# One graph network layer with scalar and vector tensor products

A Trainium2 kernel in raw Bass, and a series of changes to it. Each change is traced through the code, then its result is given.

The kernel runs in three blocks of engine programs. The first stages node features, weights and edge records; the second gathers rows of `h_dram` by indirect DMA, forms edge products on the vector and scalar engines, and sums them per node with one-hot matmuls into `gp` and then `G`. The third walks 25 blocks of `B` nodes with two slots in most buffers. For each block the tensor and scalar engines turn `G` into `a_sb`, three engines form pair products in `pairsT` and `pairs`, and 40 chunk matmuls against `W0` accumulate in `psO`, while `prod` and `vsum` carry the vector part and `finish` adds `hx_sb`. Counting semaphores, most of them in `u` and some raised in advance at the start, order the engines and free the slots.

## The inputs

The reference program's inputs, by name, type and shape:

~~~text
x: float32 [3125, 160]
src: int32 [50000]
dst: int32 [50000]
edge_attr_4: float32 [50000, 4]
node_vec1: float32 [3125, 1]
L0_gnn_wm000: float32 [64, 1, 64]
L0_gnn_wm011: float32 [64, 1, 32]
L0_gnn_wm101: float32 [32, 1, 32]
L0_gnn_wm110: float32 [32, 1, 64]
L0_gnn_lm0: float32 [64, 64]
L0_gnn_lm1: float32 [32, 32]
L0_gnn_wu000: float32 [64, 64, 64]
L0_gnn_wu011: float32 [64, 32, 32]
L0_gnn_wu101: float32 [32, 64, 32]
L0_gnn_wu110: float32 [32, 32, 64]
L0_gnn_lu0: float32 [64, 64]
L0_gnn_lu1: float32 [32, 32]
~~~

## The kernel

This version passes the check below. Parts that the changes do not touch are left out, as marked.

~~~python
from contextlib import ExitStack
import numpy as np
import concourse.bass as bass
from concourse import mybir
def gnn_layer(nc, x, src, dst, edge_attr, wm000, wm011, wm101, wm110, lm0, lm1,
              wu000, wu011, wu101, wu110, lu0, lu1, out):
    f32, i32 = mybir.dt.float32, mybir.dt.int32
    ALU, ACT, AX = mybir.AluOpType, mybir.ActivationFunctionType, mybir.AxisListType
    N, D = x.shape
    E = src.shape[0]
    M0, M1 = lm0.shape[0], lm1.shape[0]
    V = 3 * M1
    P = 128
    NB = 25
    B = N // NB
    assert B * NB == N and B <= P and M0 + V == D
    EC = -(-E // P)
    TAIL = E - (P - 1) * EC
    assert 0 < TAIL <= EC
    SC = 17
    NSC = EC // SC
    assert NSC * SC == EC
    REC = 6
    GT = 2
    GE = GT * P
    NG = (E - NB) // GE + NB
    NSLOT = 8
    NPART = 4
    AHEAD = 3
    NT = NG * GT
    DUMP = P * NT
    NPAD = P * EC - E
    GH, GD, GR, GV = 0, D, 2 * D, 2 * D + 3 * M0
    GW = GV + M1
    HALF = GW // 2
    NCH = -(-GW // P)
    GREST = GW - (NCH - 1) * P
    MAGIC = 12582912.0
    FAN_M = M0 + M1
    FAN0 = M0 * M0 + M1 * M1
    FAN1 = 2 * M0 * M1
    C3 = 1.0 / np.sqrt(3.0)
    C0 = M0 * M0 // P
    C1 = M1 * M1 // P
    NC = C0 + C1
    TQ = 4
    HC = 16
    VA = M0 - 2 * HC
    NTC = NC - HC
    NQ = NTC // TQ
    assert 2 * M0 == P and NQ * TQ == NTC
    h_dram = nc.dram_tensor("h_dram", (N, D), f32, kind="Internal").ap()
    t011_dram = nc.dram_tensor("t011_dram", (NB, B, M1 * M1), f32, kind="Internal").ap()
    h0t_dram = nc.dram_tensor("h0t_dram", (NB, M0, B), f32, kind="Internal").ap()
    rec_dram = nc.dram_tensor("rec_dram", (P * NT + NPAD, REC), f32, kind="Internal").ap()
    ctx = ExitStack()
    with ctx:
        def sb(name, shape, dt=f32):
            return ctx.enter_context(nc.sbuf_tensor(name, shape, dt))
        def sem(name):
            return ctx.enter_context(nc.semaphore(name))
        hx_sb = sb("hx_sb", [B, NB, D])
        G = sb("G", [P, NB, 2, HALF])
        ident = sb("ident", [P, P])
        Wm = sb("Wm", [P, NCH, D])
        W0 = sb("W0", [P, NC, M0])
        W101 = sb("W101", [M0, M1, M1])
        gblk_i = sb("gblk_i", [P, NG], i32)
# ... lines 69 to 77 left out
        EARLY = 3 * SC
        HB = (NB + 1) // 2
        assert (NB + 1) * EARLY <= HB * EC
        ZB = -(-NT * REC // GW)
        early = ExitStack()
        def eb(name, shape, dt=f32):
            return early.enter_context(nc.sbuf_tensor(name, shape, dt))
# ... lines 85 to 109 left out
        big = early.enter_context(nc.sbuf_tensor("one_hot_blocks", [P, NB + 1, EC], f32))
        scan = early.enter_context(nc.sbuf_tensor("running_places", [P, HB, EC], f32))
        tst = scan[0:B, :, :].rearrange("p b t -> p (b t)")[:, 0:M1 * M1]
        cps_bank = early.enter_context(nc.psum_tensor("count_prefix", [P, 512], f32))
        cps = cps_bank[:, 0:2 * (NB + 1)].rearrange("p (i b) -> p i b", i=2)
        psH = early.enter_context(nc.psum_tensor("psH", [P, 512], f32))
        psL = early.enter_context(nc.psum_tensor("psL", [P, 512], f32))
        psT0 = early.enter_context(nc.psum_tensor("psT0", [P, 2, 512], f32))
        with early, nc.Block() as block:
            @block.sync
            def _(sp):
# ... lines 121 to 128 left out
                sp.dma_start(ea[P - 1:P, 0:TAIL, :], edge_attr[(P - 1) * EC:E, :].rearrange("(p t) c -> p t c", p=1)
                             ).then_inc(s["attrs_loaded"], 16)
                sp.dma_start(hx_sb[:, :, :], x.rearrange("(b p) f -> p b f", p=B)).then_inc(s["nodes_loaded"], 16)
                sp.wait_ge(s["consts_made"], 1)
                sp.dma_start(rec_dram[0:P * NT, :].rearrange("(p t) c -> p (t c)", p=P),
# ... lines 134 to 137 left out
                def rows(r0, n, c0, w):
                    done = 0
                    while done < n:
                        c, p = divmod(r0 + done, P)
                        m = min(n - done, P - p)
                        sp.dma_start(Wm[p:p + m, c, c0:c0 + w.shape[1]], w[done:done + m, :]).then_inc(wl, 16)
                        done += m
                        loads.append(1)
# ... lines 146 to 154 left out
                for i in range(2):
                    sp.dma_start(W0[i * M0:(i + 1) * M0, 0:HC, :],
                                 wu000[i * HC:(i + 1) * HC].rearrange("u v w -> v u w")).then_inc(wl, 16)
                sp.dma_start(W0[:, HC:C0, :],
                             wu000[2 * HC:M0].rearrange("u v w -> (u v) w").rearrange("(c p) w -> p c w", p=P)
# ... lines 160 to 180 left out
            def _(pool):
                pool.memset(src_i[96:P, TAIL:EC], N).then_inc(s["edge_memset"], 1)
                pool.memset(dst_i[96:P, TAIL:EC], 0).then_inc(s["edge_memset"], 1)
                pool.memset(ea[96:P, TAIL:EC, :], 0.0).then_inc(s["edge_memset"], 1)
                pool.wait_ge(s["edge_memset"], 3)
                pool.memset(G[:, 0:ZB, :, :], 0.0).then_inc(s["consts_made"], 1)
                pool.memset(ones[:, :], 1.0).then_inc(s["consts_made"], 1)
                pool.memset(lower[:, :], 0.0).then_inc(s["consts_made"], 1)
                pool.memset(ident[:, :], 0.0).then_inc(s["consts_made"], 1)
                pool.wait_ge(s["consts_made"], 4)
                pool.affine_select(out=lower[:, :], in_=lower[:, :], compare_op=ALU.is_ge, fill=1.0,
                                   base=0, pattern=[[-1, P]], channel_multiplier=1).then_inc(s["consts_made"], 1)
                pool.affine_select(out=ident[:, :], in_=ident[:, :], compare_op=ALU.not_equal, fill=1.0,
                                   base=0, pattern=[[-1, P]], channel_multiplier=1).then_inc(s["consts_made"], 1)
                pool.iota(gidx[:, :], pattern=[[1, NG]], base=0, channel_multiplier=0,
                          allow_small_or_imprecise_dtypes=True).then_inc(s["consts_made"], 1)
                pool.wait_ge(s["consts_made"], 7)
                pool.memset(Wm[:, :, :], 0.0).then_inc(s["weights_zeroed"], 1)
                pool.memset(L1[:, :], 0.0).then_inc(s["weights_zeroed"], 1)
                pool.memset(G[:, ZB:NB, :, :], 0.0).then_inc(s["G_zeroed"], 1)
                pool.wait_ge(s["zero_sent"], 16)
                def step(t, slot):
                    pool.wait_ge(s[f"staged{slot}"], 4 * (t // 2 + 1))
                    for j in range(SC):
                        pool.indirect_dma_start(rec_dram, bass.IndirectOffsetOnAxis(ap=stage_row[:, slot, j:j + 1], axis=0),
                                                stage[:, slot, j, :], None).then_inc(s[f"scattered{slot}"], 16)
                with pool.Fori(0, NSC // 2) as i:
                    for slot in range(2):
                        pool.wait_ge(s[f"staged{slot}"], 4 * i + 4)
                        pool.sem_inc(s["scatters_begun"], 1)
                        for j in range(SC):
                            pool.indirect_dma_start(
                                rec_dram, bass.IndirectOffsetOnAxis(ap=stage_row[:, slot, j:j + 1], axis=0),
                                stage[:, slot, j, :], None).then_inc(s[f"scattered{slot}"], 16)
                for t in range(NSC // 2 * 2, NSC):
                    step(t, t % 2)
                pool.wait_ge(s["scattered0"], 16 * SC * ((NSC + 1) // 2))
                pool.wait_ge(s["scattered1"], 16 * SC * (NSC // 2))
            @block.scalar
            def _(act):
                act.wait_ge(s["attrs_loaded"], 32)
                act.wait_ge(s["edges_loaded"], 64)
                act.wait_ge(s["rows_ready"], 1)
                def step(c0, slot, value):
                    act.wait_ge(s[f"scattered{slot}"], value) if value is not None else None
                    cols = bass.ds(c0, SC)
                    act.activation(stage_row[:, slot, :], row_f[:, cols], ACT.Copy).then_inc(s[f"staged{slot}"], 1)
                    act.activation(stage[:, slot, :, 0], local[:, cols], ACT.Copy).then_inc(s[f"staged{slot}"], 1)
                    act.activation(stage[:, slot, :, 1].bitcast(i32), dst_i[:, cols], ACT.Copy
                                   ).then_inc(s[f"staged{slot}"], 1)
                    act.activation(stage[:, slot, :, 2:6], ea[:, cols, :], ACT.Copy).then_inc(s[f"staged{slot}"], 1)
                step(0, 0, None)
                step(SC, 1, None)
                step(2 * SC, 0, 16 * SC)
                act.wait_ge(s["rows_ready"], 2)
                step(3 * SC, 1, 16 * SC)
                act.wait_ge(s["var_ready"], 1)
                act.activation(mv[:, 3, :], mv[:, 1, :], ACT.Sqrt).then_inc(s["std_ready"], 1)
                act.wait_ge(s["weights_loaded"], 16 * n_weights[0])
                ws = s["weights_scaled"]
                n_scaled.append(0)
                def scaled(ap, c):
                    n_scaled[0] += 1
                    act.activation(ap, ap, ACT.Copy, scale=float(c)).then_inc(ws, 1)
                def scaled_rows(r0, n, c0, w, c):
                    done = 0
                    while done < n:
                        q, p = divmod(r0 + done, P)
                        m = min(n - done, P - p, P if p == 0 else 2 * M1 if p == 2 * M1 else M1)
                        scaled(Wm[p:p + m, q, c0:c0 + w], c)
                        done += m
                scaled_rows(GH, M0, 0, M0, 1 / np.sqrt(M0))
                scaled_rows(GD, M0, 0, M0, 1 / np.sqrt(FAN_M))
                scaled_rows(GV, M1, 0, M0, C3 / np.sqrt(FAN_M))
                for k in range(3):
                    scaled_rows(GH + M0 + k * M1, M1, M0 + k * M1, M1, 1 / np.sqrt(M1))
                    scaled_rows(GD + M0 + k * M1, M1, M0 + k * M1, M1, 1 / np.sqrt(FAN_M))
                    scaled_rows(GR + k * M0, M0, M0 + k * M1, M1, 1 / np.sqrt(FAN_M))
                scaled(W0[:, 0:C0, :], 1 / np.sqrt(FAN0))
                scaled(W0[:, C0:NC, :], C3 / np.sqrt(FAN0))
                scaled(W011[:, :, :], 1 / np.sqrt(FAN1))
                scaled(W101[:, :, :], 1 / np.sqrt(FAN1))
                scaled(L0[:, :], 1 / np.sqrt(M0))
                scaled(L1[:, :], 1 / np.sqrt(M1))
                with act.Fori(2, NSC // 2) as i:
                    for slot in range(2):
                        step(i * (2 * SC) + slot * SC, slot, i * (16 * SC))
                for t in range(NSC // 2 * 2, NSC):
                    step(t * SC, t % 2, 16 * SC * (t // 2))
            @block.tensor
            def _(pe):
                pe.wait_ge(s["consts_made"], 7)
                pe.wait_ge(s["counts_ready"], 1)
                pe.matmul(cps[:, 0, :], lower[:, :], cnt[:, :], start=True, stop=True)
                pe.matmul(cps[:, 1, :], ones[:, :], cnt[:, :], start=True, stop=True).then_inc(s["prefix_ready"], 1)
                pe.wait_ge(s["weights_scaled"], n_scaled[0])
                idn = ident[0:B, 0:B]
                with pe.Fori(0, NB) as b:
                    pe.wait_ge(hp["h_staged"], b + 1)
                    pe.transpose(psH[0:V, B:2 * B], hst[:, M0:D], idn)
                    pe.transpose(psH[0:M0, 0:B], hst[:, 0:M0], idn).then_inc(hp["h_transposed"], 1)
                    pe.wait_ge(hp["h_copied"], 2 * b + 2)
                    pe.wait_ge(hp["T011_staged"], b + 1)
                    for i in range(2):
                        last = pe.matmul(psT0[0:B, i, :], h0T[:, :],
                                         W011[:, i * 16:(i + 1) * 16, :].rearrange("p v w -> p (v w)"),
                                         start=True, stop=True)
                    last.then_inc(hp["T011_ready"], 1)
                    pe.wait_ge(hp["linear_added"], 2 * b + 2)
                    pe.matmul(psL[0:B, M0:D], h1T[:, :], L1[:, :], start=True, stop=True)
                    pe.matmul(psL[0:B, 0:M0], h0T[:, :], L0[:, :], start=True, stop=True
                              ).then_inc(hp["linear_ready"], 1)
            @block.vector
            def _(dve):
                n = [0]
                def link(ins):
                    n[0] += 1
                    ins.then_inc(s["v"], 1)
                    dve.wait_ge(s["v"], n[0])
# ... lines 300 to 358 left out
                def each(a):
                    return a.unsqueeze(2).broadcast_to([B, NB, D])
# ... lines 361 to 383 left out
                with dve.Fori(0, NB) as b:
                    at = bass.ds(b, 1)
                    dve.tensor_copy(hst[:, None, :], h_sb[:, at, :]).then_inc(hp["h_staged"], 1)
                    dve.wait_ge(hp["h_transposed"], b + 1)
                    dve.wait_ge(hp["h0T_stored"], b * 16 + 16)
# ... lines 389 to 400 left out
        rec = sums.enter_context(nc.sbuf_tensor("rec", [P, NSLOT, GT, REC], f32))
        Z = sums.enter_context(nc.sbuf_tensor("Z", [P, NSLOT, GT, GW], f32))
        O = sums.enter_context(nc.sbuf_tensor("O", [P, NSLOT, GT, B], f32))
        rv = sums.enter_context(nc.sbuf_tensor("rv", [P, 2, GT, 3, M1], f32))
        nodes = sums.enter_context(nc.sbuf_tensor("node_numbers", [P, B], f32))
        gp = sums.enter_context(nc.psum_tensor("G_part", [P, NPART, 2, 512], f32))
# ... lines 407 to 411 left out
        LOOPS, LEFT = divmod(NG, NSLOT)
        assert LEFT >= AHEAD and NSLOT % NPART == 0
        rec_rows = rec_dram[0:P * NT, :].rearrange("(p t) c -> p t c", p=P)
        def groups(eng, body):
            with eng.Fori(0, LOOPS) as i:
                for slot in range(NSLOT):
                    body(i * NSLOT + slot, i, slot)
            for slot in range(LEFT):
                body(LOOPS * NSLOT + slot, LOOPS, slot)
        with sums, nc.Block() as block:
            @block.sync
            def _(sp):
                def load(g, turn, slot):
                    sp.wait_ge(q["G_part_ready"], g + 1)
                    sp.dma_start(rec[:, slot, :, :], rec_rows[:, bass.ds(g * GT, GT), :]).then_inc(rec_in[slot], 16)
                groups(sp, load)
            @block.gpsimd
            def _(pool):
                pool.iota(nodes[:, :], pattern=[[1, B]], base=1, channel_multiplier=0,
                          allow_small_or_imprecise_dtypes=True).then_inc(q["numbers_made"], 1)
                def gather(g, turn, slot):
                    pool.wait_ge(q["G_part_ready"], g + 1)
                    pool.wait_ge(rec_in[slot], turn * 16 + 16)
                    pool.sem_inc(q["gathers_begun"], 1)
                    for j in range(GT):
                        pool.indirect_dma_start(
                            Z[:, slot, j, 0:D], None, h_dram,
                            bass.IndirectOffsetOnAxis(ap=rec[:, slot, j, 1:2].bitcast(i32), axis=0)
                        ).then_inc(gathered[slot], 16)
                groups(pool, gather)
            @block.scalar
            def _(act):
                def scale_rows(g, turn, slot):
                    act.wait_ge(gathered[slot], turn * (16 * GT) + 16 * GT)
                    for j in range(GT):
                        act.activation(Z[:, slot, j, GD:GD + D], Z[:, slot, j, GH:GH + D], ACT.Copy,
                                       scale=rec[:, slot, j, 5:6]).then_inc(q["edge_products"], 1)
                        for k in range(1, 3):
                            lo = GR + k * M0
                            act.activation(Z[:, slot, j, lo:lo + M0], Z[:, slot, j, GH:GH + M0], ACT.Copy,
                                           scale=rec[:, slot, j, 2 + k:3 + k]).then_inc(q["edge_products"], 1)
                groups(act, scale_rows)
            @block.tensor
            def _(pe):
                pe.sem_inc(q["G_part_ready"], NSLOT)
                def product(g, turn, slot):
                    pe.wait_ge(q["products"], 3 * g + 3)
                    pe.wait_ge(q["edge_products"], 3 * GT * g + 3 * GT)
                    pe.wait_ge(q["G_added"], g + 1)
                    for j in range(GT):
                        for i in range(2):
                            last = pe.matmul(gp[0:B, slot % NPART, i, 0:HALF], O[:, slot, j, :],
                                             Z[:, slot, j, i * HALF:(i + 1) * HALF], start=j == 0, stop=j == GT - 1)
                    last.then_inc(q["G_part_ready"], 1)
                groups(pe, product)
            @block.vector
            def _(dve):
                dve.sem_inc(q["G_added"], NPART)
                dve.wait_ge(q["numbers_made"], 1)
                def add(g, slot, at):
                    dve.wait_ge(q["G_part_ready"], g + 1 + NSLOT)
                    dve.wait_ge(q["G_added"], g + NPART)
                    dve.tensor_tensor(G[0:B, bass.ds(at, 1), :, :], G[0:B, bass.ds(at, 1), :, :],
                                      gp[0:B, slot % NPART:slot % NPART + 1, :, 0:HALF], ALU.add).then_inc(q["G_added"], 1)
                def products(g, turn, slot):
                    c = rec[:, slot, :, :]
                    zs = Z[:, slot, :, :]
                    h = slot % 2
                    dve.wait_ge(rec_in[slot], turn * 16 + 16)
                    dve.wait_ge(q["G_part_ready"], g + 1)
                    dve.tensor_tensor(O[:, slot, :, :], nodes[:, None, :].broadcast_to([P, GT, B]),
                                      c[:, :, 0:1].broadcast_to([P, GT, B]), ALU.is_equal).then_inc(q["products"], 1)
                    dve.wait_ge(gathered[slot], turn * (16 * GT) + 16 * GT)
                    dve.tensor_tensor(rv[:, h, :, :, :], zs[:, :, M0:D].rearrange("p j (k u) -> p j k u", k=3),
                                      c[:, :, 2:5].unsqueeze(3).broadcast_to([P, GT, 3, M1]), ALU.mult
                                      ).then_inc(q["rv_step"], 1)
                    dve.tensor_tensor(zs[:, :, GR:GR + M0], zs[:, :, 0:M0], c[:, :, 2:3].broadcast_to([P, GT, M0]),
                                      ALU.mult).then_inc(q["products"], 1)
                    dve.wait_ge(q["rv_step"], g + 1)
                    dve.tensor_reduce(zs[:, :, GV:GW], rv[:, h, :, :, :].rearrange("p j k u -> p j u k"), AX.X, ALU.add
                                      ).then_inc(q["products"], 1)
                def block_numbers(g0, n):
                    return nc.values_load_multi_w_load_instructions(
                        gblk_i[0:1, bass.ds(g0, n)], engines=[mybir.EngineType.DVE], min_val=0, max_val=NB - 1)[1]
                for g in range(AHEAD):
                    products(g, 0, g)
                with dve.Fori(0, LOOPS) as i:
                    at = block_numbers(i * NSLOT, NSLOT)
                    for slot in range(NSLOT):
                        g = i * NSLOT + slot
                        products(g + AHEAD, i + (slot + AHEAD) // NSLOT, (slot + AHEAD) % NSLOT)
                        add(g, slot, at[slot])
                at = block_numbers(LOOPS * NSLOT, LEFT)
                for slot in range(LEFT):
                    if slot + AHEAD < LEFT:
                        products(LOOPS * NSLOT + slot + AHEAD, LOOPS, slot + AHEAD)
                    add(LOOPS * NSLOT + slot, slot, at[slot])
        up = ExitStack()
        def ub(name, shape):
            return up.enter_context(nc.sbuf_tensor(name, shape, f32))
        Gs = ub("Gs", [B, 2, GW])
        hs = ub("hs", [B, 2, D])
        GT_ = ub("GT", [P, 2, NCH, B])
        a_sb = ub("agg", [B, 2, D])
        a00 = ub("a00", [B, 2, 2, M0])
        a0T = ub("a0T", [P, 2, B])
        hb = ub("hb", [P, HC, B])
        pairsT = ub("pairsT", [P, 2, HC, B])
        t011 = ub("t011", [B, 2, M1, M1])
        pairs = ub("pairs", [B, 2, NTC * P])
        q3 = ub("q3", [B, 3, M1 * M1])
        PT = ub("PT", [P, 2, TQ, B])
        prod = ub("prod", [B, 3, 2, M1, M1])
        vsum = ub("vsum", [B, 2, 3, M1])
        res = ub("res", [B, 2, D])
        psA = up.enter_context(nc.psum_tensor("psA", [P, 2, 512], f32))
        psO = up.enter_context(nc.psum_tensor("psO", [P, 2, 512], f32))
        psT = up.enter_context(nc.psum_tensor("psT", [P, 2, 512], f32))
        psP = up.enter_context(nc.psum_tensor("psP", [P, 2, 512], f32))
        u = {n: sem(n) for n in (
            "block_staged", "preparing", "prepared", "T101_ready", "T101_used", "products_by_vector",
            "products_by_pool", "vsum_ready", "pairs_by_vector", "pairs_by_pool", "pairs_by_scalar", "pool_step",
            "chunks_transposed", "chunks_copied", "chunks_summed", "res_ready", "res_stored",
            "hb_in", "loads_begun")}
        NPREP = 5
        out_v = out.rearrange("(b p) f -> p b f", p=B)
        PREP_AT = (0, 1, 2)
        T_AT = 3
        KP = 2
        stored = [sem("stored0"), sem("stored1")]
        t011_in = [sem("t011_in0"), sem("t011_in1")]
        hs_in = [sem("hs_in0"), sem("hs_in1")]
        def pipelined(eng, step):
            loops = (NB - 2) // 2
            with eng.Fori(0, loops) as i:
                for slot in range(2):
                    step(i * 2 + slot, slot, i * 2 + slot + 1)
            for b in range(2 * loops, NB):
                step(b, b % 2, b + 1 if b + 1 < NB else None)
        def pairs_free(b):
            return 1 if isinstance(b, int) and b == 0 else b * NQ - NQ + 2
        def vectors(a, slot):
            return a[:, slot, M0:D].rearrange("p (k u) -> p k u", k=3)
        with up, nc.Block() as block:
            @block.scalar
            def _(act):
                act.sem_inc(u["chunks_copied"], 2)
                act.sem_inc(u["prepared"], 1)
                def stage(b, slot):
                    act.activation(Gs[:, slot, :], G[0:B, bass.ds(b, 1), :, :].rearrange("p b i f -> p (b i f)"),
                                   ACT.Copy).then_inc(u["block_staged"], 1)
                def prepare(b, slot, part):
                    act.wait_ge(u["preparing"], 3 * b + 1 + part)
                    def copy(dst, of):
                        act.activation(dst, of, ACT.Copy).then_inc(u["prepared"], 1)
                    if part == 0:
                        copy(GT_[:, slot, 0:4, :], psA[:, 0, 0:4 * B].rearrange("p (c n) -> p c n", c=4))
                        copy(GT_[0:GREST, slot, 4, :], psA[0:GREST, 1, 0:B])
                    elif part == 1:
                        copy(a_sb[:, slot, :], psA[0:B, 0, 0:D])
                        copy(a00[:, slot, :, :], psA[0:B, 0, None, 0:M0].broadcast_to([B, 2, M0]))
                    else:
                        copy(a0T[:, slot, :], psA[:, 1, 0:B])
                def pair(b, slot, r):
                    row = 2 * HC + r
                    act.activation(pairs[:, slot, r * M0:(r + 1) * M0], a_sb[:, slot, 0:M0], ACT.Copy,
                                   scale=hs[:, slot, row:row + 1]).then_inc(u["pairs_by_scalar"], 1)
                def all_pairs(b, slot, rows):
                    act.wait_ge(u["prepared"], NPREP * b + 4)
                    act.wait_ge(hs_in[slot], (b - slot) * 8 + 16)
                    for r in rows:
                        pair(b, slot, r)
                def step(b, slot, nxt):
                    for c in range(NQ):
                        act.wait_ge(u["chunks_transposed"], b * NQ + c + 1)
                        act.wait_ge(u["chunks_summed"], b * NQ + c + 1)
                        act.activation(PT[:, c % 2, :, :], psP[:, c % 2, 0:TQ * B].rearrange("p (c n) -> p c n", c=TQ),
                                       ACT.Copy).then_inc(u["chunks_copied"], 1)
                        if nxt is not None:
                            if c in PREP_AT:
                                prepare(nxt, 1 - slot, PREP_AT.index(c))
                            if c > 0:
                                all_pairs(nxt, 1 - slot, range(VA * (c - 1) // (NQ - 1), VA * c // (NQ - 1)))
                    if not isinstance(b, int) or b + 2 < NB:
                        stage(b + 2, slot)
                stage(0, 0)
                for part in range(3):
                    prepare(0, 0, part)
                all_pairs(0, 0, range(VA))
                stage(1, 1)
                pipelined(act, step)
            @block.tensor
            def _(pe):
                pe.sem_inc(u["chunks_summed"], 2)
                idn = ident[0:B, 0:B]
                def prepare(b, slot, part):
                    if part == 0:
                        pe.wait_ge(u["block_staged"], b + 1)
                        pe.wait_ge(u["prepared"], NPREP * b + 1)
                        for c in range(4):
                            pe.transpose(psA[:, 0, c * B:(c + 1) * B], Gs[:, slot, c * P:(c + 1) * P], idn)
                        last = pe.transpose(psA[0:GREST, 1, 0:B], Gs[:, slot, 4 * P:GW], idn)
                    elif part == 1:
                        pe.wait_ge(u["prepared"], NPREP * b + 3)
                        for c in range(NCH):
                            k = P if c < NCH - 1 else GREST
                            last = pe.matmul(psA[0:B, 0, 0:D], GT_[0:k, slot, c, :], Wm[0:k, c, :],
                                             start=c == 0, stop=c == NCH - 1)
                    else:
                        pe.wait_ge(u["prepared"], NPREP * b + 5)
                        last = pe.transpose(psA[:, 1, 0:B], a00[:, slot, :, :].rearrange("p i v -> p (i v)"), idn)
                    last.then_inc(u["preparing"], 1)
                def first_products(b, slot):
                    pe.wait_ge(u["T101_used"], b + 1)
                    pe.wait_ge(u["prepared"], NPREP * b + 6)
                    for i in range(2):
                        last = pe.matmul(psT[0:B, i, :], a0T[0:M0, slot, :],
                                         W101[:, i * 16:(i + 1) * 16, :].rearrange("p u w -> p (u w)"),
                                         start=True, stop=True)
                    last.then_inc(u["T101_ready"], 1)
                def step(b, slot, nxt):
                    pe.wait_ge(u["pairs_by_vector"], b + 1)
                    pe.wait_ge(u["pairs_by_scalar"], VA * b + VA)
                    pe.wait_ge(u["pairs_by_pool"], b + 2)
                    pe.wait_ge(u["res_ready"], 2 * b + 1)
                    for c in range(NQ + 1):
                        if c < NQ:
                            pe.wait_ge(u["chunks_copied"], b * NQ + c + 1)
                            for m in range(TQ):
                                ch = c * TQ + m
                                last = pe.transpose(psP[:, c % 2, m * B:(m + 1) * B],
                                                    pairs[:, slot, ch * P:(ch + 1) * P], idn)
                            last.then_inc(u["chunks_transposed"], 1)
                        if nxt is not None and c in PREP_AT:
                            prepare(nxt, 1 - slot, PREP_AT.index(c))
                        if nxt is not None and c == T_AT:
                            first_products(nxt, 1 - slot)
                        for ch in range(HC * c // (NQ + 1), HC * (c + 1) // (NQ + 1)):
                            pe.matmul(psO[0:B, slot, 0:M0], pairsT[:, slot, ch, :], W0[:, ch, :],
                                      start=ch == 0, stop=False)
                        if c > 0:
                            pe.wait_ge(u["chunks_copied"], b * NQ + c + 2)
                            for m in range(TQ):
                                ch = (c - 1) * TQ + m
                                last = pe.matmul(psO[0:B, slot, 0:M0], PT[:, (c - 1) % 2, m, :], W0[:, HC + ch, :],
                                                 start=False, stop=ch == NTC - 1)
                            last.then_inc(u["chunks_summed"], 1)
                for part in range(3):
                    prepare(0, 0, part)
                first_products(0, 0)
                pipelined(pe, step)
            @block.gpsimd
            def _(pool):
                pool.sem_inc(u["pairs_by_pool"], 1)
                def make_pairs(b, slot):
                    pool.wait_ge(u["prepared"], NPREP * b + 4)
                    pool.wait_ge(hs_in[slot], (b - slot) * 8 + 16)
                    pool.wait_ge(u["chunks_summed"], pairs_free(b))
                    pool.wait_ge(u["pairs_by_pool"], b + 1)
                    a, h = a_sb[:, slot, :], hs[:, slot, :]
                    for k in range(3):
                        lo = M0 + k * M1
                        pool.tensor_tensor(q3[:, k, :].rearrange("p (u v) -> p u v", v=M1),
                                           h[:, lo:lo + M1].unsqueeze(2).broadcast_to([B, M1, M1]),
                                           a[:, None, lo:lo + M1].broadcast_to([B, M1, M1]), ALU.mult
                                           ).then_inc(u["pool_step"], 1)
                    pool.wait_ge(u["pool_step"], 4 * b + 3)
                    pool.tensor_tensor(q3[:, 0, :], q3[:, 0, :], q3[:, 1, :], ALU.add).then_inc(u["pool_step"], 1)
                    pool.wait_ge(u["pool_step"], 4 * b + 4)
                    pool.tensor_tensor(pairs[:, slot, VA * M0:NTC * P], q3[:, 0, :], q3[:, 2, :], ALU.add
                                       ).then_inc(u["pairs_by_pool"], 1)
                def products(b, slot):
                    pool.wait_ge(t011_in[slot], (b - slot) * 8 + 16)
                    pool.wait_ge(u["vsum_ready"], b + 1)
                    pool.tensor_tensor(prod[:, 0:KP, 0, :, :], t011[:, slot, None, :, :].broadcast_to([B, KP, M1, M1]),
                                       vectors(a_sb, slot)[:, 0:KP, :].unsqueeze(3).broadcast_to([B, KP, M1, M1]),
                                       ALU.mult).then_inc(u["products_by_pool"], 1)
                def step(b, slot, nxt):
                    products(b, slot)
                    if nxt is not None:
                        make_pairs(nxt, 1 - slot)
                make_pairs(0, 0)
                pipelined(pool, step)
            @block.vector
            def _(dve):
                dve.sem_inc(u["T101_used"], 1)
                dve.sem_inc(u["res_ready"], 4)
                dve.sem_inc(u["vsum_ready"], 1)
                def make_pairs(b, slot):
                    dve.wait_ge(u["prepared"], NPREP * b + 6)
                    dve.wait_ge(u["hb_in"], b * 32 + 32)
                    dve.wait_ge(u["chunks_summed"], pairs_free(b))
                    dve.tensor_tensor(pairsT[:, slot, :, :], hb[:, :, :], a0T[:, slot, None, :].broadcast_to([P, HC, B]),
                                      ALU.mult).then_inc(u["pairs_by_vector"], 1)
                def second_products(b, slot):
                    dve.wait_ge(u["T101_ready"], b + 1)
                    dve.wait_ge(hs_in[slot], (b - slot) * 8 + 16)
                    dve.wait_ge(u["vsum_ready"], b + 1)
                    dve.tensor_tensor(
                        prod[:, :, 1, :, :],
                        psT[0:B, :, :].rearrange("p i (c w) -> p (i c) w", w=M1)[:, None, :, :].broadcast_to([B, 3, M1, M1]),
                        vectors(hs, slot).unsqueeze(3).broadcast_to([B, 3, M1, M1]), ALU.mult
                    ).then_inc(u["T101_used"], 1)
                    dve.wait_ge(t011_in[slot], (b - slot) * 8 + 16)
                    dve.tensor_tensor(prod[:, KP:3, 0, :, :], t011[:, slot, None, :, :].broadcast_to([B, 3 - KP, M1, M1]),
                                      vectors(a_sb, slot)[:, KP:3, :].unsqueeze(3).broadcast_to([B, 3 - KP, M1, M1]),
                                      ALU.mult).then_inc(u["products_by_vector"], 1)
                def vector_sums(b, slot):
                    dve.wait_ge(u["T101_used"], b + 2)
                    dve.wait_ge(u["products_by_vector"], b + 1)
                    dve.wait_ge(u["products_by_pool"], b + 1)
                    dve.tensor_reduce(vsum[:, slot, :, :], prod[:, :, :, :, :].rearrange("p k i c w -> p k w (i c)"),
                                      AX.X, ALU.add).then_inc(u["vsum_ready"], 1)
                def finish(b, slot):
                    at = bass.ds(b, 1)
                    dve.wait_ge(u["chunks_summed"], b * NQ + NQ + 2)
                    dve.wait_ge(u["res_stored"], b + 1)
                    dve.wait_ge(u["vsum_ready"], b + 2)
                    dve.tensor_tensor(res[:, slot, None, 0:M0], psO[0:B, slot, None, 0:M0], hx_sb[:, at, 0:M0], ALU.add
                                      ).then_inc(u["res_ready"], 1)
                    dve.tensor_tensor(res[:, slot, None, M0:D].rearrange("p b (u k) -> p b u k", k=3),
                                      vsum[:, slot, :, :].rearrange("p k u -> p u k")[:, None, :, :],
                                      hx_sb[:, at, M0:D].rearrange("p b (u k) -> p b u k", k=3), ALU.add
                                      ).then_inc(u["res_ready"], 1)
                def step(b, slot):
                    second_products(b, slot)
                    if not isinstance(b, int) or b > 0:
                        finish(b - 1, 1 - slot)
                    vector_sums(b, slot)
                    if not isinstance(b, int) or b + 1 < NB:
                        make_pairs(b + 1, 1 - slot)
                make_pairs(0, 0)
                step(0, 0)
                loops = (NB - 2) // 2
                with dve.Fori(0, loops) as i:
                    for n in range(2):
                        step(i * 2 + n + 1, 1 - n)
                for b in range(2 * loops + 1, NB):
                    step(b, b % 2)
                finish(NB - 1, (NB - 1) % 2)
            @block.sync
            def _(sp):
                sp.sem_inc(u["res_stored"], 2)
                def load_hb(b):
                    for i in range(2):
                        rows = h0t_dram[bass.ds(b, 1), i * HC:(i + 1) * HC, :].rearrange("b u n -> b (u n)")
                        sp.dma_start(hb[i * M0:(i + 1) * M0, :, :].rearrange("p u n -> p (u n)")[:, None, :],
                                     rows[None, :, :].broadcast_to([M0, 1, HC * B])).then_inc(u["hb_in"], 16)
                def load(b, slot):
                    sp.dma_start(hs[:, slot, None, :], h_dram.rearrange("(b p) f -> p b f", p=B)[:, bass.ds(b, 1), :]
                                 ).then_inc(hs_in[slot], 16)
                    sp.dma_start(t011[:, slot, :, :].rearrange("p v w -> p (v w)")[:, None, :],
                                 t011_dram[bass.ds(b, 1), :, :].rearrange("b p f -> p b f")
                                 ).then_inc(t011_in[slot], 16)
                def step(b, slot, nxt):
                    if not isinstance(b, int) or b + 2 < NB:
                        sp.wait_ge(u["pairs_by_vector"], b + 2)
                        sp.sem_inc(u["loads_begun"], 1)
                        load_hb(b + 2)
                        sp.wait_ge(u["pairs_by_scalar"], b * VA + VA)
                        sp.sem_inc(u["loads_begun"], 1)
                        sp.wait_ge(u["pairs_by_pool"], b + 2)
                        sp.sem_inc(u["loads_begun"], 1)
                        sp.wait_ge(u["T101_used"], b + 2)
                        sp.sem_inc(u["loads_begun"], 1)
                        sp.wait_ge(u["products_by_pool"], b + 1)
                        sp.wait_ge(u["products_by_vector"], b + 1)
                        sp.sem_inc(u["loads_begun"], 1)
                        load(b + 2, slot)
                    sp.wait_ge(u["res_ready"], 2 * b + 6)
                    sp.dma_start(out_v[:, bass.ds(b, 1), :], res[:, slot, None, :]).then_inc(stored[slot], 16)
                    sp.wait_ge(stored[slot], (b - slot) * 8 + 16)
                    sp.sem_inc(u["res_stored"], 1)
                load(0, 0)
                load_hb(0)
                load(1, 1)
                sp.wait_ge(u["pairs_by_vector"], 1)
                load_hb(1)
                pipelined(sp, step)
                sp.wait_ge(stored[0], 16 * ((NB + 1) // 2))
                sp.wait_ge(stored[1], 16 * (NB // 2))
_INS = ["x", "src", "dst", "edge_attr_4"] + ["L0_gnn_" + n for n in (
    "wm000", "wm011", "wm101", "wm110", "lm0", "lm1", "wu000", "wu011", "wu101", "wu110", "lu0", "lu1")]
def kernel(**inputs):
# ... lines 796 to 799 left out
    for name in _INS:
        a = np.ascontiguousarray(inputs[name])
        arrays[f"in_{name}"] = a
        args.append(nc.dram_tensor(f"in_{name}", a.shape, mybir.dt.from_np(a.dtype), kind="ExternalInput").ap())
    shape = arrays["in_x"].shape
    args.append(nc.dram_tensor("out", shape, mybir.dt.float32, kind="ExternalOutput").ap())
# ... lines 806 to 809 left out
~~~

## The check

Each version is built for the chip and then run in the instruction-level simulator with its race detector on. The run must end, and the outputs must be finite and agree with the reference within bounds. A version can fail by a data race (a PSUM bank conflict among them), a semaphore race, a deadlock, NaN or inf, wrong values, a read of memory that it has not written, or a refusal by the build. The simulator fills memory that was never written with NaN and refuses most reads of bytes that still belong to an earlier tile.

## Change 1, to the kernel above

This one passes the check and is taken as given; a later change starts from it.

~~~diff
--- before.py
+++ after.py
@@ -634,6 +634,12 @@
                     pe.wait_ge(u["pairs_by_scalar"], VA * b + VA)
                     pe.wait_ge(u["pairs_by_pool"], b + 2)
                     pe.wait_ge(u["res_ready"], 2 * b + 1)
+                    chunks = iter(range(NC))
+                    def sum_chunk(pairs_T, ch):
+                        turn = next(chunks)
+                        half = slice(turn % 2 * M0, (turn % 2 + 1) * M0)
+                        return pe.matmul(psO[half, slot, 0:B], W0[:, ch, :], pairs_T,
+                                         start=turn < 2, stop=turn >= NC - 2)
                     for c in range(NQ + 1):
                         if c < NQ:
                             pe.wait_ge(u["chunks_copied"], b * NQ + c + 1)
~~~

## Change 2, on top of change 1

~~~diff
--- before.py
+++ after.py
@@ -521,6 +521,8 @@
         pairs = ub("pairs", [B, 2, NTC * P])
         q3 = ub("q3", [B, 3, M1 * M1])
         PT = ub("PT", [P, 2, TQ, B])
+        sumT = ub("sumT", [P, 2, B])
+        fold = ub("fold", [P, M0])
         prod = ub("prod", [B, 3, 2, M1, M1])
         vsum = ub("vsum", [B, 2, 3, M1])
         res = ub("res", [B, 2, D])
@@ -532,7 +534,7 @@
             "block_staged", "preparing", "prepared", "T101_ready", "T101_used", "products_by_vector",
             "products_by_pool", "vsum_ready", "pairs_by_vector", "pairs_by_pool", "pairs_by_scalar", "pool_step",
             "chunks_transposed", "chunks_copied", "chunks_summed", "res_ready", "res_stored",
-            "hb_in", "loads_begun")}
+            "hb_in", "loads_begun", "fold_made", "sums_copied", "out0_ready")}
         NPREP = 5
         out_v = out.rearrange("(b p) f -> p b f", p=B)
         PREP_AT = (0, 1, 2)
@@ -548,6 +550,14 @@
                     step(i * 2 + slot, slot, i * 2 + slot + 1)
             for b in range(2 * loops, NB):
                 step(b, b % 2, b + 1 if b + 1 < NB else None)
+        def from_second(eng, step):
+            step(0, 0)
+            loops = (NB - 2) // 2
+            with eng.Fori(0, loops) as i:
+                for n in range(2):
+                    step(i * 2 + n + 1, 1 - n)
+            for b in range(2 * loops + 1, NB):
+                step(b, b % 2)
         def pairs_free(b):
             return 1 if isinstance(b, int) and b == 0 else b * NQ - NQ + 2
         def vectors(a, slot):
@@ -594,6 +604,11 @@
                                 all_pairs(nxt, 1 - slot, range(VA * (c - 1) // (NQ - 1), VA * c // (NQ - 1)))
                     if not isinstance(b, int) or b + 2 < NB:
                         stage(b + 2, slot)
+                    act.wait_ge(u["chunks_summed"], b * NQ + NQ + 2)
+                    act.activation(sumT[:, slot, :], psO[:, slot, 0:B], ACT.Copy).then_inc(u["sums_copied"], 1)
+                for i in range(2):
+                    half = slice(i * M0, (i + 1) * M0)
+                    act.activation(fold[half, :], ident[half, half], ACT.Copy).then_inc(u["fold_made"], 1)
                 stage(0, 0)
                 for part in range(3):
                     prepare(0, 0, part)
@@ -629,7 +644,12 @@
                                          W101[:, i * 16:(i + 1) * 16, :].rearrange("p u w -> p (u w)"),
                                          start=True, stop=True)
                     last.then_inc(u["T101_ready"], 1)
-                def step(b, slot, nxt):
+                def fold_sums(b, slot):
+                    pe.wait_ge(u["sums_copied"], b + 1)
+                    pe.matmul(psO[0:B, slot, P:P + M0], sumT[:, slot, :], fold[:, :], start=True, stop=True
+                              ).then_inc(u["out0_ready"], 1)
+                def step(b, slot):
+                    nxt = b + 1 if not isinstance(b, int) or b + 1 < NB else None
                     pe.wait_ge(u["pairs_by_vector"], b + 1)
                     pe.wait_ge(u["pairs_by_scalar"], VA * b + VA)
                     pe.wait_ge(u["pairs_by_pool"], b + 2)
@@ -653,19 +673,20 @@
                         if nxt is not None and c == T_AT:
                             first_products(nxt, 1 - slot)
                         for ch in range(HC * c // (NQ + 1), HC * (c + 1) // (NQ + 1)):
-                            pe.matmul(psO[0:B, slot, 0:M0], pairsT[:, slot, ch, :], W0[:, ch, :],
-                                      start=ch == 0, stop=False)
+                            sum_chunk(pairsT[:, slot, ch, :], ch)
+                        if c == 1 and (not isinstance(b, int) or b > 0):
+                            fold_sums(b - 1, 1 - slot)
                         if c > 0:
                             pe.wait_ge(u["chunks_copied"], b * NQ + c + 2)
                             for m in range(TQ):
-                                ch = (c - 1) * TQ + m
-                                last = pe.matmul(psO[0:B, slot, 0:M0], PT[:, (c - 1) % 2, m, :], W0[:, HC + ch, :],
-                                                 start=False, stop=ch == NTC - 1)
+                                last = sum_chunk(PT[:, (c - 1) % 2, m, :], HC + (c - 1) * TQ + m)
                             last.then_inc(u["chunks_summed"], 1)
                 for part in range(3):
                     prepare(0, 0, part)
                 first_products(0, 0)
-                pipelined(pe, step)
+                pe.wait_ge(u["fold_made"], 2)
+                from_second(pe, step)
+                fold_sums(NB - 1, (NB - 1) % 2)
             @block.gpsimd
             def _(pool):
                 pool.sem_inc(u["pairs_by_pool"], 1)
@@ -730,10 +751,10 @@
                                       AX.X, ALU.add).then_inc(u["vsum_ready"], 1)
                 def finish(b, slot):
                     at = bass.ds(b, 1)
-                    dve.wait_ge(u["chunks_summed"], b * NQ + NQ + 2)
+                    dve.wait_ge(u["out0_ready"], b + 1)
                     dve.wait_ge(u["res_stored"], b + 1)
                     dve.wait_ge(u["vsum_ready"], b + 2)
-                    dve.tensor_tensor(res[:, slot, None, 0:M0], psO[0:B, slot, None, 0:M0], hx_sb[:, at, 0:M0], ALU.add
+                    dve.tensor_tensor(res[:, slot, None, 0:M0], psO[0:B, slot, None, P:P + M0], hx_sb[:, at, 0:M0], ALU.add
                                       ).then_inc(u["res_ready"], 1)
                     dve.tensor_tensor(res[:, slot, None, M0:D].rearrange("p b (u k) -> p b u k", k=3),
                                       vsum[:, slot, :, :].rearrange("p k u -> p u k")[:, None, :, :],
~~~

The change accumulates each block's scalar output transposed in two partition halves of `psO`, copies it to `sumT`, and adds the halves with a matmul against `fold`. Two things are to be checked: whether the `start` flags of `sum_chunk` and `fold_sums` clear no partial sum still needed in `psO`, and whether the waits on `sums_copied`, `out0_ready` and `res_ready` can all be met in order.

`psO` is `[P, 2, 512]` in fp32, so each slot is one 2 KiB bank. Each step calls `sum_chunk` 16 + 24 = 40 = `NC` times; even turns write partitions 0-63, odd turns 64-127, and only turns 0 and 1 carry `start`. The Trainium skill's page "PSUM — Partial Sum Buffer" limits a starting matmul's clearing to its bank and the 32-partition quadrants it writes, so neither start touches the other half. `fold_sums(b - 1, 1 - slot)` starts in the other bank, on columns 128-191, once `sums_copied` has reached b. Block b - 1 is then summed and copied, so no needed partial sum is cleared.

The scalar engine copies block b - 1 when `chunks_summed` reaches 6b + 2, which is 2 in advance plus six from each of b steps. The tensor engine's step b finds that copy at `c == 1` and raises `out0_ready` to b, which `finish(b - 1)` awaits. Step b itself opens on `res_ready` 2b + 1, the first increment of `finish(b - 2)`, fed by the fold in step b - 1. Every wait looks to earlier work, and `fold_sums(NB - 1, ...)` serves the last `finish`.

Verdict: it passes the check.

Result: the version passed the check.

## Change 3, on top of change 2

~~~diff
--- before.py
+++ after.py
@@ -48,7 +48,7 @@
     VA = M0 - 2 * HC
     NTC = NC - HC
     NQ = NTC // TQ
-    assert 2 * M0 == P and NQ * TQ == NTC
+    assert 2 * M0 == P and NQ * TQ == NTC and VA % (2 * TQ) == 0
     h_dram = nc.dram_tensor("h_dram", (N, D), f32, kind="Internal").ap()
     t011_dram = nc.dram_tensor("t011_dram", (NB, B, M1 * M1), f32, kind="Internal").ap()
     h0t_dram = nc.dram_tensor("h0t_dram", (NB, M0, B), f32, kind="Internal").ap()
@@ -539,7 +539,7 @@
         out_v = out.rearrange("(b p) f -> p b f", p=B)
         PREP_AT = (0, 1, 2)
         T_AT = 3
-        KP = 2
+        VP = 12
         stored = [sem("stored0"), sem("stored1")]
         t011_in = [sem("t011_in0"), sem("t011_in1")]
         hs_in = [sem("hs_in0"), sem("hs_in1")]
@@ -651,8 +651,6 @@
                 def step(b, slot):
                     nxt = b + 1 if not isinstance(b, int) or b + 1 < NB else None
                     pe.wait_ge(u["pairs_by_vector"], b + 1)
-                    pe.wait_ge(u["pairs_by_scalar"], VA * b + VA)
-                    pe.wait_ge(u["pairs_by_pool"], b + 2)
                     pe.wait_ge(u["res_ready"], 2 * b + 1)
                     chunks = iter(range(NC))
                     def sum_chunk(pairs_T, ch):
@@ -663,6 +661,10 @@
                     for c in range(NQ + 1):
                         if c < NQ:
                             pe.wait_ge(u["chunks_copied"], b * NQ + c + 1)
+                            if 2 * TQ * c < VA:
+                                pe.wait_ge(u["pairs_by_scalar"], VA * b + 2 * TQ * (c + 1))
+                            else:
+                                pe.wait_ge(u["pairs_by_pool"], b + 2)
                             for m in range(TQ):
                                 ch = c * TQ + m
                                 last = pe.transpose(psP[:, c % 2, m * B:(m + 1) * B],
@@ -710,8 +712,8 @@
                 def products(b, slot):
                     pool.wait_ge(t011_in[slot], (b - slot) * 8 + 16)
                     pool.wait_ge(u["vsum_ready"], b + 1)
-                    pool.tensor_tensor(prod[:, 0:KP, 0, :, :], t011[:, slot, None, :, :].broadcast_to([B, KP, M1, M1]),
-                                       vectors(a_sb, slot)[:, 0:KP, :].unsqueeze(3).broadcast_to([B, KP, M1, M1]),
+                    pool.tensor_tensor(prod[:, :, 0, 0:VP, :], t011[:, slot, None, 0:VP, :].broadcast_to([B, 3, VP, M1]),
+                                       vectors(a_sb, slot)[:, :, 0:VP].unsqueeze(3).broadcast_to([B, 3, VP, M1]),
                                        ALU.mult).then_inc(u["products_by_pool"], 1)
                 def step(b, slot, nxt):
                     products(b, slot)
@@ -740,8 +742,9 @@
                         vectors(hs, slot).unsqueeze(3).broadcast_to([B, 3, M1, M1]), ALU.mult
                     ).then_inc(u["T101_used"], 1)
                     dve.wait_ge(t011_in[slot], (b - slot) * 8 + 16)
-                    dve.tensor_tensor(prod[:, KP:3, 0, :, :], t011[:, slot, None, :, :].broadcast_to([B, 3 - KP, M1, M1]),
-                                      vectors(a_sb, slot)[:, KP:3, :].unsqueeze(3).broadcast_to([B, 3 - KP, M1, M1]),
+                    n = M1 - VP
+                    dve.tensor_tensor(prod[:, :, 0, VP:M1, :], t011[:, slot, None, VP:M1, :].broadcast_to([B, 3, n, M1]),
+                                      vectors(a_sb, slot)[:, :, VP:M1].unsqueeze(3).broadcast_to([B, 3, n, M1]),
                                       ALU.mult).then_inc(u["products_by_vector"], 1)
                 def vector_sums(b, slot):
                     dve.wait_ge(u["T101_used"], b + 2)
@@ -762,19 +765,13 @@
                                       ).then_inc(u["res_ready"], 1)
                 def step(b, slot):
                     second_products(b, slot)
+                    vector_sums(b, slot)
                     if not isinstance(b, int) or b > 0:
                         finish(b - 1, 1 - slot)
-                    vector_sums(b, slot)
                     if not isinstance(b, int) or b + 1 < NB:
                         make_pairs(b + 1, 1 - slot)
                 make_pairs(0, 0)
-                step(0, 0)
-                loops = (NB - 2) // 2
-                with dve.Fori(0, loops) as i:
-                    for n in range(2):
-                        step(i * 2 + n + 1, 1 - n)
-                for b in range(2 * loops + 1, NB):
-                    step(b, b % 2)
+                from_second(dve, step)
                 finish(NB - 1, (NB - 1) % 2)
             @block.sync
             def _(sp):
~~~

The change asserts that `VA` divides by `2 * TQ`, waits for `pairs` per chunk, splits the `t011` products at row `VP`, and runs `vector_sums` before `finish`. Two things are to be checked: whether each chunk's wait on `pairs_by_scalar` or `pairs_by_pool` covers every column its transposes read, and whether a wait still orders the GpSimd `products` before `a_sb` is overwritten.

`M0` is 64 and `M1` is 32, so `VA` is 32, `NQ` is 6 and `2 * TQ` is 8; the assertion holds. Group c transposes columns 512c to 512c + 511 of `pairs`, which are eight rows of 64 columns. The scalar engine emits its 32 rows in ascending order, one increment each, and its queue is strict FIFO by the Trainium skill's page "PSUM — Partial Sum Buffer". The wait for `VA * b + 2 * TQ * (c + 1)` thus covers rows 8c to 8c + 7 for c = 0 to 3. Groups 4 and 5 read columns 2048 to 3071, exactly GpSimd's `VA * M0:NTC * P`, and await `pairs_by_pool` at b + 2, the count for block b.

`a_sb[:, 1 - slot, :]` is rewritten for block b + 1 during step b, after GpSimd's `products(b - 1)` used it. Step b opens on `pairs_by_vector` at b + 1, raised by `make_pairs(b)`. In the vector engine's step b - 1 that call follows `vector_sums(b - 1)`, whose wait on `products_by_pool` demands b, the completion of `products(b - 1)`. The row split changes neither the semaphore nor its count: one increment per block, with rows 0-11 and 12-31 covering `M1` = 32.

Verdict: it passes the check.

Result: the version passed the check.

## Change 4, on top of change 2

~~~diff
--- before.py
+++ after.py
@@ -673,13 +673,14 @@
                         if nxt is not None and c == T_AT:
                             first_products(nxt, 1 - slot)
                         for ch in range(HC * c // (NQ + 1), HC * (c + 1) // (NQ + 1)):
-                            sum_chunk(pairsT[:, slot, ch, :], ch)
-                        if c == 1 and (not isinstance(b, int) or b > 0):
-                            fold_sums(b - 1, 1 - slot)
+                            pe.matmul(psO[0:B, slot, 0:M0], pairsT[:, slot, ch, :], W0[:, ch, :],
+                                      start=ch == 0, stop=False)
                         if c > 0:
                             pe.wait_ge(u["chunks_copied"], b * NQ + c + 2)
                             for m in range(TQ):
-                                last = sum_chunk(PT[:, (c - 1) % 2, m, :], HC + (c - 1) * TQ + m)
+                                ch = (c - 1) * TQ + m
+                                last = pe.matmul(psO[0:B, slot, 0:M0], PT[:, (c - 1) % 2, m, :], W0[:, HC + ch, :],
+                                                 start=False, stop=ch == NTC - 1)
                             last.then_inc(u["chunks_summed"], 1)
                 for part in range(3):
                     prepare(0, 0, part)
@@ -762,19 +763,13 @@
                                       ).then_inc(u["res_ready"], 1)
                 def step(b, slot):
                     second_products(b, slot)
+                    vector_sums(b, slot)
                     if not isinstance(b, int) or b > 0:
                         finish(b - 1, 1 - slot)
-                    vector_sums(b, slot)
                     if not isinstance(b, int) or b + 1 < NB:
                         make_pairs(b + 1, 1 - slot)
                 make_pairs(0, 0)
-                step(0, 0)
-                loops = (NB - 2) // 2
-                with dve.Fori(0, loops) as i:
-                    for n in range(2):
-                        step(i * 2 + n + 1, 1 - n)
-                for b in range(2 * loops + 1, NB):
-                    step(b, b % 2)
+                from_second(dve, step)
                 finish(NB - 1, (NB - 1) % 2)
             @block.sync
             def _(sp):
~~~

The change returns the chunk matmuls to `psO[0:B, slot, 0:M0]`, drops the `fold_sums` call inside `step`, and runs `vector_sums` before `finish`. Two things are to be checked: whether `out0_ready` reaches `b + 1` for every `finish(b)` that waits on it, and whether the parts of `psO` that the copy to `sumT` and `finish` read hold the values they expect.

`out0_ready` is raised only in `fold_sums`, whose one remaining call, for block 24, stands after the tensor engine's last step. `finish(0)` awaits a count of 1. Step 2 of the tensor engine awaits `res_ready` at 5, has 4 in advance, and needs `finish(0)` for the fifth. `finish(0)` needs the fold, the fold needs step 24, and step 24 lies behind step 2: a deadlock. It is not met first, because the scalar engine's copy to `sumT` ends its step 0 and awaits only `chunks_summed` at 8, which the tensor engine's step 0 reaches.

That copy reads `psO[:, slot, 0:B]`: all 128 partitions and `B` columns. The chunk matmuls now write `psO[0:B, slot, 0:M0]`, 64 columns on `B` partitions. Columns 64 to `B` - 1 and partitions from `B` up are unwritten; whatever `B` up to 128 is, some of the read lies there. `gp` was `[P, NPART, 2, 512]`, all eight banks, so these banks belonged to `G_part`. The first copy reads bytes still belonging to that earlier tensor, and what was written is also not in the transposed layout that `sumT` expects.

Verdict: it reads memory that it has not written, or goes out of bounds.

Result: the version read memory that it had not written, or went out of bounds.

~~~text
RuntimeError: Attempt to read data for psum tensor psO (id: 7) accessed memory that's potentially conflicting with
  - G_part (line 406, 
~~~
